# A change to a kernel

A Trainium2 kernel in raw Bass. Each change is traced through the code before it is run; then its result is given, and at the end why.

## The inputs

From the reference program:

~~~python
kernel_name = 'mk_vit_tower_cls_d1_tok_img1024_r4_d450f7'
~~~

The reference program's inputs, by name, type and shape:

~~~text
x: float32 [128, 3, 224, 224]
cls_tok: float32 [1, 1, 256]
L0_tok_W: float32 [256, 768]
L0_tok_b: float32 [256]
L0_attn_W_DQ: float32 [128, 16]
L0_attn_W_UQ: float32 [16, 128]
L0_attn_W_DKV: float32 [256, 16]
L0_attn_W_UKV: float32 [32, 256]
L0_attn_W_QR: float32 [64, 16]
L0_attn_W_KR: float32 [64, 16]
L0_attn_W_O: float32 [16, 16]
L0_attn_q_norm_w: float32 [16]
L0_attn_k_norm_w: float32 [16]
L0_ffn_cn_w1: float32 [256, 256]
L0_ffn_cn_b1: float32 [256]
L0_ffn_cn_w2: float32 [256, 128]
L0_ffn_cn_b2: float32 [128]
L0_ffn_cn_w3: float32 [128, 64]
L0_ffn_cn_b3: float32 [64]
L0_ffn_cn_w4: float32 [64, 1]
L0_ffn_cn_b4: float32 [1]
L0_ffn_gc_w1: float32 [256, 128]
L0_ffn_gc_b1: float32 [128]
L0_ffn_gc_w2: float32 [128, 64]
L0_ffn_gc_b2: float32 [64]
L0_ffn_gc_w3: float32 [64, 1]
L0_ffn_gc_b3: float32 [1]
L0_ffn_adaptive_range: float32 [1]
~~~

## The kernel

This version passes the check below. Parts that the changes do not touch are left out, as marked.

~~~python
from contextlib import ExitStack
import concourse.bass as bass
from concourse import mybir
F32 = mybir.dt.float32
BF16 = mybir.dt.bfloat16
F32R = mybir.dt.float32r
ALU = mybir.AluOpType
ACT = mybir.ActivationFunctionType
AX = mybir.AxisListType
P = 128
D = 256
FT = D // P
H = 16
HD = D // H
SLOT = 32
# ... lines 16 to 21 left out
Q, K, V, R = range(4)
def build(nc, a, out):
    B, _, KT, NP = a["x"].shape
    T = NP + 1
    TS = [P, T - P]
    T1 = TS[1]
    TE = T + T % 2
# ... lines 29 to 36 left out
    with ctx:
        def sb(name, shape, dt=F32):
            return ctx.enter_context(nc.sbuf_tensor(name, shape, dt))
        def sem(name):
            return ctx.enter_context(nc.semaphore(name))
        ps = ctx.enter_context(nc.psum_tensor("ps", [P, 8, 512], F32))
# ... lines 43 to 47 left out
        ident = sb("ident", [P, P])
        ident_b = sb("ident_b", [P, P], BF16)
        ident_r = sb("ident_r", [P, P], F32R)
        pair_sel = sb("pair_sel", [P, H // 2], F32R)
        parity = sb("parity", [P, 2])
        mask0 = sb("mask0", [P, 4, P], BF16)
        mask1 = sb("mask1", [P, 2, E1], BF16)
# ... lines 55 to 86 left out
        xb = sb("xb", [P, 2, KT, T])
        h = sb("h", [P, 4, 2, D])
        h1 = sb("h1", [P, 2, 2, D])
        st = sb("st", [P, 2, 6])
        mv = sb("mv", [P, 2, 2])
        ve = sb("ve", [P, 2, 1])
# ... lines 93 to 99 stand in the diff
        rs = sb("rs", [P, 2, 2 * H])
        xh = sb("xh", [P, 2, 2 * H])
        y2 = sb("y2", [P, 2, 2 * H])
        rms = sb("rms", [P, 2, 2 * H])
        mx = sb("mx", [P, 2, H])
        p0 = sb("p0", [P, 4, 4, T])
        p1 = sb("p1", [P, 4, 4, T1])
        ctxT = sb("ctxT", [P, HG, T])
        rden = sb("rden", [P, 2, H])
        att = sb("att", [P, 2, D])
        mv2 = sb("mv2", [P, 2, 4, 2])
        with ExitStack() as first:
            def sb0(name, shape, dt=F32):
                return first.enter_context(nc.sbuf_tensor(name, shape, dt))
# ... lines 114 to 120 stand in the diff
        hl = sb("hl", [P, 2, 2, 2, D])
        hk = sb("hk", [P, 2, 2, 2, D])
# ... lines 123 to 126 left out
        X = sb("X", [P, 2, 3, FT, N2])
# ... lines 128 to 134 left out
        a3 = sb("a3", [F3, 2, N2])
        th = sb("th", [P, 2, N2])
# ... lines 137 to 148 stand in the diff
        s_cv = sem("dve_constants")
        s_pw = sem("weight_products_ready")
        s_pwc = sem("weight_products_copied")
        x_loaded = [sem("x_loaded0"), sem("x_loaded1")]
        h1_stored = [sem("h1_stored0"), sem("h1_stored1")]
        tok_done = sem("tok_done")
        h_ready = sem("h_ready")
# ... lines 156 to 161 left out
        hnT_ready = sem("hnT_ready")
        qkv_done = sem("qkv_done")
        qkv_ready = sem("qkv_ready")
# ... lines 165 to 176 left out
        q2_ready = sem("q2_ready")
        k2_ready = sem("k2_ready")
        mxP_ready = sem("mxP_ready")
        k_ready = sem("k_ready")
        qk_transposed = sem("qk_transposed")
        qT_ready = sem("qT_ready")
        kT_ready = sem("kT_ready")
        qZ_loaded = sem("q_padded")
        kZ_loaded = [sem("k_padded_pairs0_3"), sem("k_padded_pairs4_7")]
        s_done = sem("scores_done")
        s_max = sem("scores_max")
        mx_transposed = sem("mx_transposed")
        t_done = sem("scoresT_done")
        e_done = sem("exp_done")
        m_done = sem("masked")
        pv_done = sem("pv_done")
        ctx0_ready = sem("ctx0_ready")
        ctx1_ready = sem("ctx1_ready")
        ctx_transposed = sem("ctx_transposed")
        rden_done = sem("rden_done")
        att_ready = sem("att_ready")
# ... lines 198 to 224 left out
        small_w = [
# ... lines 226 to 241 left out
            (gc_b1[:], a["gc_b1"].rearrange("(p o) -> p o", o=1)),
            (gc_b2[:], a["gc_b2"].rearrange("(p o) -> p o", o=1)),
# ... lines 244 to 263 stand in the diff
        def _(sp):
            for dst, src in small_w:
                sp.dma_start(dst, src).then_inc(s_w, 16)
            sp.wait_ge(s_w, N_W - 16)
            sp.dma_start(tok_add[0:1, 0, :], a["cls"]).then_inc(s_w, 16)
            def load_x(m, par):
                sp.dma_start(xb[:, par, :, 1:T], a["x"][m]).then_inc(x_loaded[par], 16)
            def store_h1(m, par):
                sp.wait_ge(h1_ready, m * 2 + 1)
                sp.dma_start(h1_dram[m, 0:P, :], h1[:, par, 0, :]).then_inc(h1_stored[par], 16)
                sp.wait_ge(h1_ready, m * 2 + 2)
                sp.dma_start(h1_dram[m, P:T, :], h1[0:T1, par, 1, :]).then_inc(h1_stored[par], 16)
            load_x(0, 0)
            load_x(1, 1)
            sp.wait_ge(s_cv, 1)
            sp.wait_ge(s_pwc, 5)
            for n in range(8):
                sp.dma_start(w_qkv[HD * n:HD * n + HD, :, n, :], small[:, :, :]).then_inc(s_blk, 16)
            sp.wait_ge(s_cv, N_CV)
            def pad(dst, src, pairs_, s):
# ... lines 284 to 308 stand in the diff
                for t in range(2):
                    src = h1_dram[:, t * P:t * P + TS[t], :].rearrange("(g n) p d -> g p n d", n=2)
                    sp.dma_start(dst[0:TS[t], c, t, :, :], src[i * 2 + c]).then_inc(s[c], 16)
# ... lines 312 to 340 left out
        def _(pool):
# ... lines 342 to 368 left out
            def select(m, i):
                wait(e_done, m * 12 + 3 * i + 2)
                v = p0[:, i, :, 0:P]
                g.affine_select(out=v, in_=v, compare_op=ALU.is_ge, fill=0.0, base=0,
                                pattern=[[0, HG], [1, P]], channel_multiplier=-1).then_inc(m_done, 1)
                wait(e_done, m * 12 + 3 * i + 3)
                v = p1[:T1, i, :, :]
                g.affine_select(out=v, in_=v, compare_op=ALU.is_ge, fill=0.0, base=0,
                                pattern=[[0, HG], [1, T1]], channel_multiplier=-1).then_inc(m_done, 1)
            def residual(m, r):
                for t in range(2):
                    M = TS[t]
                    pool.wait_ge(att_ready, m * 2 + t + 1)
                    if later(m, 2):
# ... lines 383 to 404 stand in the diff
                pool.wait_ge(ve2_done[c], i + 1)
                g.tensor_tensor(rstd2[:, c, :], ve2[:, c, :], power[:, 0:4], ALU.pow).then_inc(rstd2_done[c], 1)
            with pool.Fori(0, PAIRS) as i:
# ... lines 408 to 410 left out
        def _(act):
            s = nc.scalar
# ... lines 413 to 419 stand in the diff
                                 ps[:, (b0, b1)[jj], 0:2 * TE].rearrange("p (a b) -> p a b", b=TE)[:, :, 0:T],
                                 ACT.Exp).then_inc(e_done, 1)
                act.wait_ge(t_done, m * 12 + 3 * i + 3)
                s.activation(p1[:T1, i, :, :], ps[:T1, b2, 0:4 * E1].rearrange("p (a b) -> p a b", b=E1)[:, :, 0:T1],
                             ACT.Exp).then_inc(e_done, 1)
            def hnT_copy(m, t):
                act.wait_ge(hnT_done, m * 2 + t + 1)
# ... lines 427 to 438 stand in the diff
                act.wait_ge(ss_ready, n)
                s.activation(ls[:M, t, :], ss[:M, t, :], ACT.Ln, bias=rms_eps[:M, 0:1], scale=1.0 / HD)\
# ... lines 441 to 495 stand in the diff
                    copy(X[:, c, 0, f, :], ps[:, 4 * c + f, 0:N2]).then_inc(x_ready[c], 1)
            def gnet(i, c, l):
                act.wait_ge(g_done[c], i * 3 + l + 1)
                if l == 0:
                    s.activation(ga1[:, c, :], ps[:G1, 4 * c + 3, 0:2], ACT.Gelu, bias=gc_b1[:, 0:1],
                                 scale=1.0 / T).then_inc(g_ready[c], 1)
# ... lines 502 to 563 left out
        def _(dve):
            v = nc.vector
            v.memset(w_qkv[:], 0.0).then_inc(s_cv, 1)
            v.memset(qkv[:], 0.0).then_inc(s_cv, 1)
            v.memset(xb[:, :, :, 0:1], 0.0).then_inc(s_cv, 1)
            v.memset(mxP[:].bitcast(F32), 0.0).then_inc(s_cv, 1)
            v.memset(qZ[:].bitcast(F32), 0.0).then_inc(s_cv, 1)
# ... lines 571 to 581 stand in the diff
            v.tensor_copy(ident_b[:], ident[:]).then_inc(s_cv, 1)
            v.tensor_copy(ident_r[:], ident[:]).then_inc(s_cv, 1)
            v.tensor_tensor(pair_sel[:], ident[:, 0:H:2], ident[:, 1:H:2], ALU.add).then_inc(s_cv, 1)
            v.tensor_reduce(parity[:], ident[:, 0:H].rearrange("p (j c) -> p c j", c=2), AX.X, ALU.add).then_inc(s_cv, 1)
# ... lines 586 to 613 left out
            def hn_apply(m, par, t):
                M = TS[t]
                dve.wait_ge(rstd_done, m * 2 + t + 1)
                v.tensor_scalar(hn[:M, t, :], h[:M, par, t, :], mv[:M, t, 0:1], rstd[:M, t, :],
                                ALU.subtract, ALU.mult).then_inc(hn_ready, 1)
# ... lines 619 to 632 stand in the diff
                v.tensor_scalar(xh[:M, t, :], ss[:M, t, :], -0.5 / HD, -0.5 * RMS_EPS, ALU.mult, ALU.add)\
                 .then_inc(xh_ready, 1)
                dve.wait_ge(rs_ready, n)
                y = rs[:M, t, :]
                v.tensor_tensor(y2[:M, t, :], y, y, ALU.mult).then_inc(y2_ready, 1)
                dve.wait_ge(xh_ready, n)
                dve.wait_ge(y2_ready, n)
                v.tensor_tensor(y2[:M, t, :], y2[:M, t, :], xh[:M, t, :], ALU.mult).then_inc(y2x_ready, 1)
                dve.wait_ge(y2x_ready, n)
# ... lines 642 to 669 stand in the diff
                v.tensor_copy(ctxT[:, 2 * jj:2 * jj + 2, :], ps[:, W[jj], 0:N2].rearrange("p (a b) -> p a b", b=T))\
                 .then_inc(done, 1)
            def attend(m):
                for t in range(2):
                    M = TS[t]
                    c = ps[:M, CB[t], :].rearrange("p (h d) -> p h d", d=SLOT)
                    dve.wait_ge(ctx_transposed, m * 2 + t + 1)
                    v.reciprocal(rden[:M, t, :], c[:, :, HD]).then_inc(rden_done, 1)
                    dve.wait_ge(rden_done, m * 2 + t + 1)
                    if later(m, 1):
                        dve.wait_ge(h1_ready, m * 2 + t - 1)
                    r = rden[:M, t, :].rearrange("p (h o) -> p h o", o=1).to_broadcast([M, H, HD])
                    v.tensor_tensor(att[:M, t, :].rearrange("p (h d) -> p h d", d=HD), c[:, :, 0:HD], r,
# ... lines 683 to 733 stand in the diff
                    t, n = divmod(k, 2)
                    v.bn_stats(st2[:TS[t], c, k, :], hl[:TS[t], c, t, n, :]).then_inc(bn2_done[c], 1)
                dve.wait_ge(bn2_done[c], i * 4 + 4).then_inc(dve_waits, 1)
                for k in range(4):
                    M = TS[k // 2]
# ... lines 739 to 756 left out
            def update(i, c, cyc, first):
                n = i * CYCLES + cyc + 1
                old, new = X[:, c, state(cyc)], X[:, c, state(cyc + 1)]
# ... lines 760 to 823 left out
        def _(pe):
            t_ = nc.tensor
            pe.wait_ge(s_w, N_W)
            t_.matmul(ps[:HD, 0, 0:HD], wdq[:], wuqT[:], start=True, stop=True).then_inc(s_pw, 1)
            for c in range(2):
                mm = t_.matmul(ps[:HD, 1, 0:HD], wdkv[:, c, :], wukvT[:, c, 0:HD], start=c == 0, stop=c == 1)
            mm.then_inc(s_pw, 1)
            for c in range(2):
                mm = t_.matmul(ps[:HD, 2, 0:HD], wukvT[:, c, HD:2 * HD], wdkv[:, c, :], start=c == 0, stop=c == 1)
# ... lines 833 to 839 left out
            def tok(m, par, t, ks):
                M = TS[t]
                for k in ks:
                    mm = t_.matmul(ps[:M, W[t], 0:D], xb[:, par, k, t * P:t * P + M], w_tok[:, k, :],
                                   start=k == 0, stop=k == KT - 1)
                if KT - 1 in ks:
                    mm.then_inc(tok_done, 1)
# ... lines 847 to 853 stand in the diff
                pe.wait_ge(hn_ready, m * 2 + t + 1)
                for f in range(FT):
                    mm = t_.transpose(ps[:, HB[t], f * T + t * P:f * T + t * P + M],
                                      hn[:M, t, f * P:f * P + P], ident[:M, :M])
# ... lines 858 to 872 stand in the diff
                                   pair_sel[:, j:j + 1].to_broadcast([P, M]), mxP[:, :, queries],
                                   start=False, stop=last)
                    if last:
# ... lines 876 to 883 stand in the diff
                    products(*first[x_])
                if i == 0:
                    pe.wait_ge(mxP_ready, m * 2 + 2)
                for x_ in range(2):
                    less_max(*first[x_], True)
                if i > 1:
                    pe.wait_ge(e_done, n - 3)
                for x_ in range(2):
# ... lines 892 to 908 stand in the diff
                for j2 in range(2):
                    h = 2 * (2 * b + j2)
                    for t in range(2):
                        M = (P, E1)[t]
                        mm = t_.transpose(ps[:, banks[b], j2 * TE + t * P:j2 * TE + t * P + M].bitcast(F32R),
                                          x2[:M, t, h:h + 2, :, :].rearrange("p h s d -> p (h s d)"),
                                          ident_r[:M, :M])
                mm.then_inc(qk_transposed, 1)
            def ctx_transpose(m, t):
                M = TS[t]
                for j in range(4):
# ... lines 920 to 1042 stand in the diff
                    for k in range(4):
                        t, n = divmod(k, 2)
                        M = TS[t]
                        mm = t_.transpose(ps[:, 4 * c + f, n * T + t * P:n * T + t * P + M],
                                          hn2[:M, c, k, f * P:f * P + P], ident[:M, :M])
                    mm.then_inc(x_done[c], 1)
            def gnet(i, c, l):
                b = 4 * c + 3
                if l == 0:
                    pe.wait_ge(gsum_ready[c], i + 1)
                    for f in range(FT):
                        mm = t_.matmul(ps[:G1, b, 0:2], gc_w1[:, f, :], gsum[:, c, f, :], start=f == 0,
                                       stop=f == FT - 1)
                else:
                    pe.wait_ge(g_ready[c], i * 3 + l)
                    mm = t_.matmul(ps[:G2, b, 0:2], gc_w2[:], ga1[:, c, :], start=True, stop=True) if l == 1 else \
                        t_.matmul(ps[:, b, 0:2], gc_w3r[:], ga2[:, c, :], start=True, stop=True)
                mm.then_inc(g_done[c], 1)
            def layer(i, c, cyc, l, prev=True, nxt=True):
                n = (i * CYCLES + cyc) * 5
                last = cyc == CYCLES - 1
                if l == 0:
                    if last and nxt:
                        pe.wait_ge(x_ready[c], i * 2 + 4)
                    for f in range(FT):
# ... lines 1068 to 1071 left out
                        for mt in range(2):
                            mm = t_.matmul(ps[:, 4 * c + mt, 0:N2], cn_w1[:, f, mt * P:mt * P + P],
# ... lines 1074 to 1145 left out
def kernel(**inputs):
# ... lines 1147 to 1152 left out
    B, C, Hh, Ww = x.shape
    S = 16
    gh, gw = Hh // S, Ww // S
    KT = C * S * S // P
# ... lines 1157 to 1184 left out
~~~

## The check

Each version is built for the chip and then run in the instruction-level simulator with its race detector on. The run must end, and the outputs must be finite and agree with the reference within bounds. A version can fail by a data race, a semaphore race, a deadlock, NaN or inf, wrong values, a read of memory that it has not written, or a refusal by the build. The simulator fills memory that was never written with NaN and refuses most reads of bytes that still belong to an earlier tile.

## Change 1, to the kernel above

~~~diff
--- before.py
+++ after.py
@@ -93,7 +93,7 @@
         rstd = sb("rstd", [P, 2, 1])
         hn = sb("hn", [P, 2, D])
         hnT = sb("hnT", [P, FT, T])
-        qkv = sb("qkv", [P, 2, 2, 4, H, SLOT])
+        qkv = sb("qkv", [P, 4, 2, 4, H, HD + 1])
         sq = sb("sq", [P, 2, 2, H, HD])
         ss = sb("ss", [P, 2, 2 * H])
         ls = sb("ls", [P, 2, 2 * H])
@@ -114,7 +114,7 @@
             q2 = sb0("q2", [P, 2, H, 4, HD], F32R)
             k2 = sb0("k2", [P, 2, H, 4, HD], F32R)
             qT = sb0("qT", [P, H // 2, TE], F32R)
-            kT = sb0("kT", [P, H // 2, TE], F32R)
+            kT = sb0("kT", [P, 2, H // 2, TE], F32R)
             qZ = sb0("qZ", [P, 2, H // 2, TE], F32R)
             kZ = sb0("kZ", [P, 2, H // 2, TE], F32R)
             mxP = sb0("mxP", [P, 2, TE], F32R)
@@ -137,12 +137,13 @@
         base = sb("base", [P, 2, FT, N2])
         u0 = sb("u0", [P, 2, N2])
         u1 = sb("u1", [P, 2, N2])
-        SB, SA, TT, TK, W = (1, 2), 0, (3, 4), 5, (6, 7)
-        SETS = ((SB[0], SB[1], SA), (TT[0], TT[1], TK))
-        KB = (TT[0], TT[1], TK, SB[0])
-        QB = (SB[1], SA, TT[0], TT[1])
-        HB = (SB[1], SA)
-        CB = (TK, SB[0])
+        SETS = ((0, 1, 2), (3, 4, 5))
+        RING = (0, 1, 2, 3)
+        W = (6, 7)
+        KB, QB = (3, 4, 0, 1), (2, 3, 4, 5)
+        HB = (4, 5)
+        PB = ((4, 6), (7, 5))
+        MB, CB = 0, (1, 2)
         s_w = sem("weights_loaded")
         s_blk = sem("qkv_blocks_loaded")
         s_cp = sem("pool_constants")
@@ -244,20 +245,18 @@
             (gc_b3[:, 0:1], a["gc_b3"].partition_broadcast(P)),
             (ar[:], a["ar"].partition_broadcast(P)),
         ]
-        N_CV = 19
+        N_CV = 21
         N_W = 16 * (len(small_w) + 1)
-        def images(step):
-            step(-1, 3, False, False, True)
-            step(0, 0, False, True, True)
-            step(1, 1, True, True, True)
-            step(2, 2, True, True, True)
-        def more_images(eng, step):
-            with eng.Fori(0, (B - 4) // 4) as i:
+        def images(eng, step):
+            for n in range(-1, 7):
+                step(n, n % 4)
+            with eng.Fori(0, (B - 8) // 4) as i:
                 for r in range(4):
-                    step(i * 4 + 3 + r, (3 + r) % 4, True, True, True)
-            step(B - 1, 3, True, True, False)
-            step(B, 0, True, False, False)
-            step(B + 1, 1, False, False, False)
+                    step(i * 4 + 7 + r, (3 + r) % 4)
+            for n in range(B - 1, B + 3):
+                step(n, n % 4)
+        def there(m):
+            return not isinstance(m, int) or 0 <= m < B
         def later(m, n):
             return not isinstance(m, int) or m >= n
         @block.sync
@@ -284,25 +283,29 @@
                 for c in range(2):
                     rows = slice(c * P // 2, c * P // 2 + P // 2)
                     sp.dma_start(dst[rows, c, pairs_, :].bitcast(F32), src[rows, pairs_, :].bitcast(F32)).then_inc(s, 16)
-            def step(n, r, old, new, nxt):
-                par = r % 2
-                if later(n, 2):
-                    store_h1(n - 2, par)
-                if new:
+            def step(n, r):
+                par = 1 - r % 2
+                if there(n - 3):
+                    store_h1(n - 3, par)
+                if there(n - 1):
                     for half in range(2):
-                        sp.wait_ge(kT_ready, n * 4 + 2 * half + 2)
-                        pad(kZ, kT, slice(4 * half, 4 * half + 4), kZ_loaded[half])
-                    sp.wait_ge(qT_ready, n * 4 + 4)
+                        sp.wait_ge(kT_ready, n * 4 + 2 * half - 2)
+                        pad(kZ, kT[:, par], slice(4 * half, 4 * half + 4), kZ_loaded[half])
+                    if there(n - 2):
+                        sp.wait_ge(t_done, n * 12 - 12)
+                    else:
+                        sp.wait_ge(qT_ready, n * 4)
                     pad(qZ, qT, slice(0, H // 2), qZ_loaded)
-                if nxt and not (isinstance(n, int) and n + 3 >= B):
+                if there(n + 3):
                     sp.wait_ge(tok_done, n * 2 + 4)
-                    load_x(n + 3, 1 - par)
-            images(step)
+                    load_x(n + 3, par)
+            for n in range(-1, 3):
+                step(n, n % 4)
             with sp.Fori(0, (B - 8) // 4) as i:
                 for r in range(4):
-                    step(i * 4 + 3 + r, (3 + r) % 4, True, True, True)
-            for n in range(B - 5, B + 2):
-                step(n, n % 4, n <= B, n < B, n < B - 1)
+                    step(i * 4 + 3 + r, (3 + r) % 4)
+            for n in range(B - 5, B + 3):
+                step(n, n % 4)
             for par in range(2):
                 sp.wait_ge(h1_stored[par], 16 * B + 1)
             def load2(dst, i, c, s):
@@ -383,22 +386,22 @@
                         pool.wait_ge(h1_stored[r % 2], m * 16 - 16 * (r % 2) + 1)
                     g.tensor_tensor(h1[:M, r % 2, t, :], h[:M, r, t, :], att[:M, t, :], ALU.add)\
                      .then_inc(h1_ready, 1)
-            def step(n, r, old, new, nxt):
-                if later(n, 2):
-                    residual(n - 2, (r + 2) % 4)
-                if old:
-                    select(n - 1, 0)
-                    select(n - 1, 1)
-                if nxt:
+            def step(n, r):
+                if there(n - 3):
+                    residual(n - 3, (r + 1) % 4)
+                if there(n - 2):
+                    select(n - 2, 0)
+                    select(n - 2, 1)
+                if there(n + 1):
                     norm(n + 1, 0)
-                if old:
-                    select(n - 1, 2)
-                    select(n - 1, 3)
-                if nxt:
+                if there(n - 2):
+                    select(n - 2, 2)
+                if there(n + 1):
                     norm(n + 1, 1)
+                if there(n - 2):
+                    select(n - 2, 3)
             pool.wait_ge(s_w, N_W)
-            images(step)
-            more_images(pool, step)
+            images(pool, step)
             def norm2(i, c):
                 wait(mv2_ready[c], i * 4 + 4)
                 g.tensor_scalar(ve2[:, c, :], mv2[:, c, :, 1], LN_EPS, None, ALU.add).then_inc(ve2_done[c], 1)
@@ -413,7 +416,7 @@
             def copy(o, i_):
                 return s.activation(o, i_, ACT.Copy)
             def exps(m, i):
-                b0, b1, b2 = SETS[1 - i % 2]
+                b0, b1, b2 = SETS[i % 2]
                 for jj in range(2):
                     act.wait_ge(t_done, m * 12 + 3 * i + jj + 1)
                     s.activation(p0[:, i, 2 * jj:2 * jj + 2, :],
@@ -427,12 +430,12 @@
                 a, b = t * P, t * P + TS[t]
                 copy(hnT[:, :, a:b], ps[:, HB[t], 0:N2].rearrange("p (f n) -> p f n", f=FT)[:, :, a:b])\
                     .then_inc(hnT_ready, 1)
-            def qkv_copy(m, par, t, f):
-                M = TS[t]
-                bank = ps[:M, W[f], :].rearrange("p (s h d) -> p s h d", s=4, d=HD)
+            def qkv_copy(m, r, t, f):
+                M = TS[t]
+                bank = ps[:M, PB[t][f], :].rearrange("p (s h d) -> p s h d", s=4, d=HD)
                 act.wait_ge(qkv_done, m * 4 + 2 * t + f + 1)
                 s.activation(sq[:M, t, :, 8 * f:8 * f + 8, :], bank[:, Q:K + 1], ACT.Square).then_inc(sq_ready, 1)
-                copy(qkv[:M, par, t, :, 8 * f:8 * f + 8, 0:HD], bank).then_inc(qkv_ready, 1)
+                copy(qkv[:M, r, t, :, 8 * f:8 * f + 8, 0:HD], bank).then_inc(qkv_ready, 1)
             def rms(m, t):
                 M = TS[t]
                 n = m * 2 + t + 1
@@ -441,55 +444,57 @@
                  .then_inc(ls_ready, 1)
                 act.wait_ge(ls_ready, n)
                 s.activation(rs[:M, t, :], ls[:M, t, :], ACT.Exp, scale=-0.5).then_inc(rs_ready, 1)
-            def q_high_part(m, par, t):
+            def q_high_part(m, r, t):
                 M = TS[t]
                 act.wait_ge(qk_normed, m * 2 + t + 1)
-                x_ = qkv[:M, par, t, Q, :, 0:HD].rearrange("p h (o d) -> p h o d", o=1)
+                x_ = qkv[:M, r, t, Q, :, 0:HD].rearrange("p h (o d) -> p h o d", o=1)
                 copy(q2[:M, t, :, 0:3:2, :], x_.to_broadcast([M, H, 2, HD])).then_inc(q_high, 1)
-            def kT_copy(m, b):
+            def kT_copy(m, par, b):
                 act.wait_ge(qk_transposed, m * 8 + b + 1)
-                copy(kT[:, 2 * b:2 * b + 2, :], ps[:, KB[b], 0:2 * TE].rearrange("p (a b) -> p a b", b=TE))\
+                copy(kT[:, par, 2 * b:2 * b + 2, :], ps[:, KB[b], 0:2 * TE].rearrange("p (a b) -> p a b", b=TE))\
                     .then_inc(kT_ready, 1)
             def qT_copy(m, b):
                 act.wait_ge(qk_transposed, m * 8 + 4 + b + 1)
                 copy(qT[:, 2 * b:2 * b + 2, :], ps[:, QB[b], 0:2 * TE].rearrange("p (a b) -> p a b", b=TE))\
                     .then_inc(qT_ready, 1)
-            def step(n, r, old, new, nxt):
-                par = r % 2
-                if new:
-                    qkv_copy(n, par, 0, 0)
-                    qkv_copy(n, par, 0, 1)
-                    qkv_copy(n, par, 1, 0)
-                    qkv_copy(n, par, 1, 1)
-                if old:
-                    exps(n - 1, 0)
-                if new:
+            def step(n, r):
+                if there(n - 1):
+                    for b in range(4):
+                        kT_copy(n - 1, 1 - r % 2, b)
+                if there(n):
                     rms(n, 0)
-                if old:
-                    exps(n - 1, 1)
-                if new:
+                if there(n - 1):
+                    if there(n - 2):
+                        act.wait_ge(qZ_loaded, n * 32 - 32)
+                    qT_copy(n - 1, 0)
+                    qT_copy(n - 1, 1)
+                if there(n):
                     rms(n, 1)
-                if old:
-                    exps(n - 1, 2)
-                if new:
-                    q_high_part(n, par, 0)
-                if old:
-                    exps(n - 1, 3)
-                if new:
-                    q_high_part(n, par, 1)
-                    for b in range(4):
-                        kT_copy(n, b)
-                    for b in range(4):
-                        qT_copy(n, b)
-                if nxt:
+                if there(n - 1):
+                    qT_copy(n - 1, 2)
+                    qT_copy(n - 1, 3)
+                if there(n - 2):
+                    exps(n - 2, 0)
+                    exps(n - 2, 1)
+                if there(n):
+                    q_high_part(n, r, 0)
+                if there(n - 2):
+                    exps(n - 2, 2)
+                if there(n):
+                    q_high_part(n, r, 1)
+                if there(n - 2):
+                    exps(n - 2, 3)
+                if there(n + 1):
                     hnT_copy(n + 1, 0)
                     hnT_copy(n + 1, 1)
+                    for t in range(2):
+                        for f in range(2):
+                            qkv_copy(n + 1, (r + 1) % 4, t, f)
             s.add_instruction(mybir.InstLoadActFuncSet(name=nc.get_next_instruction_name(), ins=[], outs=[],
                                                        engine=s.engine, act_func_set_id=LN_EXP_SET))
             act.wait_ge(s_cv, N_CV)
             act.wait_ge(s_cp, 10)
-            images(step)
-            more_images(act, step)
+            images(act, step)
             def x_copy(i, c):
                 for f in range(FT):
                     act.wait_ge(x_done[c], i * 2 + f + 1)
@@ -571,11 +576,13 @@
             v.memset(kZ[:].bitcast(F32), 0.0).then_inc(s_cv, 1)
             v.memset(q2[:].bitcast(F32), 0.0).then_inc(s_cv, 1)
             v.memset(k2[:].bitcast(F32), 0.0).then_inc(s_cv, 1)
+            for b in W:
+                v.memset(ps[:, b, :], 0.0).then_inc(s_cv, 1)
             dve.wait_ge(s_cv, 2)
             v.memset(qkv[:, :, :, V, :, HD:HD + 1].rearrange("p a t h o -> p (a t) h o"), 1.0).then_inc(s_cv, 1)
             dve.wait_ge(s_w, N_W)
             v.tensor_scalar(wq_row[:], wq_row[:], float(HD) ** -0.5, None, ALU.mult).then_inc(s_cv, 1)
-            dve.wait_ge(s_cv, 10)
+            dve.wait_ge(s_cv, 12)
             v.tensor_tensor(wk_row[:], wk_row[:], wq_row[:], ALU.mult).then_inc(s_cv, 1)
             dve.wait_ge(s_cp, 10)
             v.memset(mv2[:], 1.0).then_inc(s_cv, 1)
@@ -619,14 +626,14 @@
             def mxT_copy(m):
                 dve.wait_ge(mx_transposed, m + 1)
                 for c in range(2):
-                    v.tensor_scalar(mxP[:H, c, 0:T], ps[:H, SA, 0:T], parity[:H, c:c + 1], None, ALU.mult)\
+                    v.tensor_scalar(mxP[:H, c, 0:T], ps[:H, MB, 0:T], parity[:H, c:c + 1], None, ALU.mult)\
                      .then_inc(mxP_ready, 1)
             def rms_sum(m, t):
                 M = TS[t]
                 dve.wait_ge(sq_ready, m * 4 + 2 * t + 2)
                 v.tensor_reduce(ss[:M, t, :], sq[:M, t].rearrange("p s h d -> p (s h) d"), AX.X, ALU.add)\
                  .then_inc(ss_ready, 1)
-            def rms_mul(m, par, t):
+            def rms_mul(m, r_, t):
                 M = TS[t]
                 n = m * 2 + t + 1
                 dve.wait_ge(ss_ready, n)
@@ -642,28 +649,30 @@
                 v.scalar_tensor_tensor(rms[:M, t, :], y2[:M, t, :], 1.5, y, ALU.add, ALU.mult)\
                  .then_inc(rms_ready, 1)
                 dve.wait_ge(rms_ready, n)
-                qk = qkv[:M, par, t, Q:K + 1, :, 0:HD]
+                qk = qkv[:M, r_, t, Q:K + 1, :, 0:HD]
                 r = rms[:M, t, :].rearrange("p (s h o) -> p s h o", s=2, o=1).to_broadcast([M, 2, H, HD])
                 v.tensor_tensor(qk, qk, r, ALU.mult).then_inc(qk_normed, 1)
-            def k_sum(m, par, t):
+            def k_sum(m, r, t):
                 M = TS[t]
                 n = m * 2 + t + 1
                 dve.wait_ge(qk_normed, n)
-                k = qkv[:M, par, t, K, :, 0:HD]
+                k = qkv[:M, r, t, K, :, 0:HD]
                 wk = wk_row[:M, :].rearrange("p (o d) -> p o d", o=1).to_broadcast([M, H, HD])
                 v.tensor_tensor(k, k, wk, ALU.mult).then_inc(kw_done, 1)
                 dve.wait_ge(kw_done, n)
-                v.tensor_tensor(k, k, qkv[:M, par, t, R, :, 0:HD], ALU.add).then_inc(k_ready, 1)
+                v.tensor_tensor(k, k, qkv[:M, r, t, R, :, 0:HD], ALU.add).then_inc(k_ready, 1)
                 dve.wait_ge(k_ready, n)
+                if t == 0 and there(m - 1):
+                    dve.wait_ge(qk_transposed, m * 8 - 4)
                 k4 = k.rearrange("p h (o d) -> p h o d", o=1).to_broadcast([M, H, 2, HD])
                 v.tensor_copy(k2[:M, t, :, 0:2, :], k4).then_inc(k_high, 1)
                 dve.wait_ge(k_high, n)
                 v.tensor_tensor(k2[:M, t, :, 2, :], k, k2[:M, t, :, 0, :].bitcast(F32), ALU.subtract)\
                  .then_inc(k2_ready, 1)
-            def q_low_part(m, par, t):
+            def q_low_part(m, r, t):
                 M = TS[t]
                 dve.wait_ge(q_high, m * 2 + t + 1)
-                v.tensor_tensor(q2[:M, t, :, 1, :], qkv[:M, par, t, Q, :, 0:HD], q2[:M, t, :, 0, :].bitcast(F32),
+                v.tensor_tensor(q2[:M, t, :, 1, :], qkv[:M, r, t, Q, :, 0:HD], q2[:M, t, :, 0, :].bitcast(F32),
                                 ALU.subtract).then_inc(q2_ready, 1)
             def ctx_copy(m, jj, done):
                 dve.wait_ge(pv_done, m * 2 + jj + 1)
@@ -683,51 +692,54 @@
                                     ALU.mult).then_inc(att_ready, 1)
             def maxima(m, i):
                 n = m * 12 + 3 * i
-                b0, b1, b2 = SETS[i % 2]
+                b0, b1, b2 = (RING[(3 * i + u) % 4] for u in range(3))
                 dve.wait_ge(s_done, n + 1)
-                v.tensor_reduce(mx[:, 0, 4 * i:4 * i + 4], ps[:, b2, :].rearrange("p (a b) -> p a b", b=P),
+                v.tensor_reduce(mx[:, 0, 4 * i:4 * i + 4], ps[:, b0, :].rearrange("p (a b) -> p a b", b=P),
                                 AX.X, ALU.max, negate=True).then_inc(s_max, 1)
-                for jj in range(2):
+                for jj, b in enumerate((b1, b2)):
                     dve.wait_ge(s_done, n + 2 + jj)
                     v.tensor_reduce(mx[:T1, 1, 4 * i + 2 * jj:4 * i + 2 * jj + 2],
-                                    ps[:T1, (b0, b1)[jj], 0:2 * TE].rearrange("p (a b) -> p a b", b=TE),
+                                    ps[:T1, b, 0:2 * TE].rearrange("p (a b) -> p a b", b=TE),
                                     AX.X, ALU.max, negate=True).then_inc(s_max, 1)
-            def step(n, r, old, new, nxt):
-                par, xr = r % 2, (r + 1) % 4
-                if later(n, 2):
-                    attend(n - 2)
-                if old:
-                    for i in range(4):
-                        maxima(n - 1, i)
-                    mxT_copy(n - 1)
-                if new:
+            def step(n, r):
+                xr = (r + 1) % 4
+                if there(n - 3):
+                    attend(n - 3)
+                if there(n):
                     rms_sum(n, 0)
                     rms_sum(n, 1)
-                if nxt:
+                    rms_mul(n, r, 0)
+                    k_sum(n, r, 0)
+                if there(n + 1):
                     embed(n + 1, xr, 0)
                     stats(n + 1, xr, 0)
-                if new:
-                    rms_mul(n, par, 0)
-                    k_sum(n, par, 0)
-                    rms_mul(n, par, 1)
-                    k_sum(n, par, 1)
-                if nxt:
+                if there(n):
+                    rms_mul(n, r, 1)
+                    k_sum(n, r, 1)
+                if there(n + 1):
                     hn_apply(n + 1, xr, 0)
-                if new:
-                    q_low_part(n, par, 0)
-                if nxt:
+                if there(n):
+                    q_low_part(n, r, 0)
+                if there(n + 1):
                     embed(n + 1, xr, 1)
                     stats(n + 1, xr, 1)
-                if new:
-                    q_low_part(n, par, 1)
-                if old:
-                    ctx_copy(n - 1, 0, ctx0_ready)
-                if nxt:
+                if there(n):
+                    q_low_part(n, r, 1)
+                if there(n - 1):
+                    maxima(n - 1, 0)
+                if there(n + 1):
                     hn_apply(n + 1, xr, 1)
-                if old:
-                    ctx_copy(n - 1, 1, ctx1_ready)
-            images(step)
-            more_images(dve, step)
+                if there(n - 2):
+                    ctx_copy(n - 2, 0, ctx0_ready)
+                if there(n - 1):
+                    maxima(n - 1, 1)
+                if there(n - 2):
+                    ctx_copy(n - 2, 1, ctx1_ready)
+                if there(n - 1):
+                    maxima(n - 1, 2)
+                    maxima(n - 1, 3)
+                    mxT_copy(n - 1)
+            images(dve, step)
             def stats2(i, c):
                 dve.wait_ge(hl_loaded[c], i * 32 + 32)
                 for k in range(4):
@@ -847,7 +859,7 @@
             def mx_transpose(m):
                 for t in range(2):
                     M = TS[t]
-                    mm = t_.transpose(ps[:H, SA, t * P:t * P + M], mx[:M, t, :], ident[:M, :M])
+                    mm = t_.transpose(ps[:H, MB, t * P:t * P + M], mx[:M, t, :], ident[:M, :M])
                 mm.then_inc(mx_transposed, 1)
             def hn_transpose(m, t):
                 M = TS[t]
@@ -858,15 +870,15 @@
                 mm.then_inc(hnT_done, 1)
             def project(m, t, f):
                 M = TS[t]
-                t_.matmul(ps[:M, W[f], :], hnT[:, f, t * P:t * P + M],
+                t_.matmul(ps[:M, PB[t][f], :], hnT[:, f, t * P:t * P + M],
                           w_qkv[:].rearrange("p s h d -> p (s h d)"), start=True, stop=True).then_inc(qkv_done, 1)
-            def scoresT(m, i):
+            def scoresT(m, par, i):
                 n = m * 12 + 3 * i
-                b0, b1, b2 = SETS[1 - i % 2]
+                b0, b1, b2 = SETS[i % 2]
                 def products(b, x_, j, keys, queries):
                     M, N = keys.stop - keys.start, queries.stop - queries.start
                     t_.matmul(ps[:M, b, x_ * 2 * N:x_ * 2 * N + 2 * N].rearrange("p (a b) -> p a b", b=N),
-                              kT[:, j, keys], qZ[:, :, j, queries], start=x_ == 0, stop=False)
+                              kT[:, par, j, keys], qZ[:, :, j, queries], start=x_ == 0, stop=False)
                 def less_max(b, x_, j, keys, queries, last):
                     M, N = keys.stop - keys.start, queries.stop - queries.start
                     mm = t_.matmul(ps[:M, b, x_ * 2 * N:x_ * 2 * N + 2 * N].rearrange("p (a b) -> p a b", b=N),
@@ -876,8 +888,6 @@
                         mm.then_inc(t_done, 1)
                 first = [(b, 0, 2 * i + x_, slice(0, P), slice(0, TE)) for x_, b in enumerate((b0, b1))]
                 second = [(b2, x_, 2 * i + x_, slice(P, T), slice(P, TE)) for x_ in range(2)]
-                if i == 0:
-                    pe.wait_ge(qZ_loaded, m * 32 + 32)
                 for x_ in range(2):
                     if i > 1:
                         pe.wait_ge(e_done, n - 5 + x_)
@@ -892,17 +902,17 @@
                     products(*second[x_])
                 for x_ in range(2):
                     less_max(*second[x_], x_ == 1)
-            def pv(m, par, jj):
+            def pv(m, r, jj):
                 pe.wait_ge(m_done, m * 8 + 4 * jj + 4)
                 for j2 in range(2):
                     j = 2 * jj + j2
                     for i in range(4):
                         t_.matmul(ps[SLOT * i:SLOT * i + HD + 1, W[jj], j2 * T:j2 * T + T],
-                                  qkv[:, par, 0, V, 4 * j + i, 0:HD + 1], p0[:, j, i, :], start=True, stop=False,
+                                  qkv[:, r, 0, V, 4 * j + i, :], p0[:, j, i, :], start=True, stop=False,
                                   tile_position=(0, SLOT * i))
                     for i in range(4):
                         mm = t_.matmul(ps[SLOT * i:SLOT * i + HD + 1, W[jj], j2 * T + P:j2 * T + T],
-                                       qkv[:T1, par, 1, V, 4 * j + i, 0:HD + 1], p1[:T1, j, i, :], start=False, stop=True,
+                                       qkv[:T1, r, 1, V, 4 * j + i, :], p1[:T1, j, i, :], start=False, stop=True,
                                        tile_position=(0, SLOT * i))
                 mm.then_inc(pv_done, 1)
             def qk_transpose(x2, banks, b):
@@ -920,123 +930,133 @@
                     mm = t_.transpose(ps[:M, CB[t], j * P:j * P + P], ctxT[:, j, t * P:t * P + M], ident[:, :])
                 mm.then_inc(ctx_transposed, 1)
             def scores(m, i):
-                n = m * 12 + 3 * i
-                b0, b1, b2 = SETS[i % 2]
-                if i > 1:
-                    pe.wait_ge(s_max, n - 5)
-                for x_ in range(2):
-                    j = 2 * i + x_
-                    t_.matmul(ps[:, b2, x_ * 2 * P:x_ * 2 * P + 2 * P].rearrange("p (a b) -> p a b", b=P),
-                              qT[:, j, 0:P], kZ[:, :, j, 0:P], start=x_ == 0, stop=False)
-                t_.matmul(ps[:, b2, :], ident_b[:], mask0[:].rearrange("p a b -> p (a b)"), start=False, stop=True)\
-                  .then_inc(s_done, 1)
-                for jj, b in enumerate((b0, b1)):
-                    if i > 1:
-                        pe.wait_ge(s_max, n - 4 + jj)
-                    bank = ps[:T1, b, 0:2 * TE].rearrange("p (a b) -> p a b", b=TE)
-                    j = 2 * i + jj
-                    t_.matmul(bank, qT[:, j, P:T], kZ[:, :, j, :], start=True, stop=False)
-                    t_.matmul(bank[:, :, P:TE], ident_b[:T1, :T1], mask1[:T1], start=False, stop=True)\
-                      .then_inc(s_done, 1)
-            def step(n, r, old, new, nxt):
-                o, x, par, xpar = n - 1, n + 1, r % 2, 1 - r % 2
+                for u in range(3):
+                    use = 3 * i + u
+                    b = RING[use % 4]
+                    if use >= 4:
+                        pe.wait_ge(s_max, m * 12 + use - 3)
+                    if u == 0:
+                        for x_ in range(2):
+                            j = 2 * i + x_
+                            t_.matmul(ps[:, b, x_ * 2 * P:x_ * 2 * P + 2 * P].rearrange("p (a b) -> p a b", b=P),
+                                      qT[:, j, 0:P], kZ[:, :, j, 0:P], start=x_ == 0, stop=False)
+                        t_.matmul(ps[:, b, :], ident_b[:], mask0[:].rearrange("p a b -> p (a b)"),
+                                  start=False, stop=True).then_inc(s_done, 1)
+                    else:
+                        j = 2 * i + u - 1
+                        bank = ps[:T1, b, 0:2 * TE].rearrange("p (a b) -> p a b", b=TE)
+                        t_.matmul(bank, qT[:, j, P:T], kZ[:, :, j, :], start=True, stop=False)
+                        t_.matmul(bank[:, :, P:TE], ident_b[:T1, :T1], mask1[:T1], start=False, stop=True)\
+                          .then_inc(s_done, 1)
+            def step(n, r):
+                m, o, x = n - 1, n - 2, n + 1
+                xpar = 1 - r % 2
                 def embed_part(t, part):
-                    tok(x, xpar, t, (2 * part, 2 * part + 1))
-                if new:
-                    if isinstance(n, int) and n == 0:
-                        pe.wait_ge(s_blk, 128)
-                    pe.wait_ge(hnT_ready, n * 2 + 1)
-                    project(n, 0, 0)
-                    project(n, 0, 1)
-                    pe.wait_ge(hnT_ready, n * 2 + 2)
-                if old:
-                    if later(n, 2):
-                        pe.wait_ge(att_ready, n * 2 - 2)
+                    if there(x):
+                        if part == 0:
+                            if t == 0:
+                                pe.wait_ge(x_loaded[xpar], x * 8 + 16 - 8 * xpar)
+                            if there(n):
+                                pe.wait_ge(qkv_ready, n * 4 + 2 + t)
+                        tok(x, xpar, t, (2 * part, 2 * part + 1))
+                if there(m):
+                    pe.wait_ge(k2_ready, n * 2)
+                    qk_transpose(k2, KB, 0)
+                    if there(n):
+                        pe.wait_ge(qkv_ready, n * 4 + 1)
+                    qk_transpose(k2, KB, 1)
+                embed_part(0, 0)
+                if there(m):
+                    if there(o):
+                        pe.wait_ge(mxP_ready, n * 2 - 2)
+                    qk_transpose(k2, KB, 2)
+                    if there(n - 3):
+                        pe.wait_ge(att_ready, n * 2 - 4)
+                    qk_transpose(k2, KB, 3)
+                elif there(n - 3):
+                    pe.wait_ge(att_ready, n * 2 - 4)
+                embed_part(0, 1)
+                if there(m):
+                    pe.wait_ge(q2_ready, n * 2)
+                    qk_transpose(q2, QB, 0)
+                    pe.wait_ge(kT_ready, n * 4 - 3)
+                    qk_transpose(q2, QB, 1)
+                embed_part(0, 2)
+                if there(m):
+                    pe.wait_ge(kT_ready, n * 4 - 2)
+                    qk_transpose(q2, QB, 2)
+                    if there(n):
+                        pe.wait_ge(qkv_ready, n * 4 + 4)
+                    qk_transpose(q2, QB, 3)
+                elif there(n):
+                    pe.wait_ge(qkv_ready, n * 4 + 4)
+                if there(o):
+                    if there(m):
+                        pe.wait_ge(kT_ready, n * 4)
+                        pe.wait_ge(qT_ready, n * 4 - 3)
+                    pe.wait_ge(qZ_loaded, n * 32 - 32)
+                    scoresT(o, r % 2, 0)
+                embed_part(1, 0)
+                if there(o):
+                    if there(m):
+                        pe.wait_ge(qT_ready, n * 4)
+                    scoresT(o, r % 2, 1)
+                embed_part(1, 1)
+                if there(o):
+                    scoresT(o, r % 2, 2)
+                embed_part(1, 2)
+                if there(o):
+                    scoresT(o, r % 2, 3)
+                if there(m):
+                    if there(o):
+                        pe.wait_ge(e_done, n * 12 - 15)
                     pe.wait_ge(qT_ready, n * 4)
                     pe.wait_ge(kZ_loaded[0], n * 32)
-                    scores(o, 0)
-                    scores(o, 1)
-                if new:
-                    pe.wait_ge(qkv_ready, n * 4 + 1)
-                    project(n, 1, 0)
-                if old:
+                    scores(m, 0)
+                if there(o):
+                    pe.wait_ge(e_done, n * 12 - 12)
+                if there(x):
+                    hn_transpose(x, 0)
+                if there(m):
+                    scores(m, 1)
+                if there(o):
+                    if there(x):
+                        pe.wait_ge(h_ready, x * 2 + 1)
+                    pv(o, (r + 2) % 4, 0)
+                if there(x):
+                    hn_transpose(x, 1)
+                if there(o):
+                    if there(x):
+                        pe.wait_ge(h_ready, x * 2 + 2)
+                    pv(o, (r + 2) % 4, 1)
+                if there(m):
                     pe.wait_ge(kZ_loaded[1], n * 32)
-                    scores(o, 2)
-                if new:
-                    pe.wait_ge(qkv_ready, n * 4 + 2)
-                    project(n, 1, 1)
-                if old:
-                    scores(o, 3)
-                if nxt:
-                    pe.wait_ge(x_loaded[xpar], x * 8 + 16 - 8 * xpar)
-                    if new:
-                        pe.wait_ge(qkv_ready, n * 4 + 3)
-                    embed_part(0, 0)
-                if old:
+                    scores(m, 2)
+                if there(x):
+                    if isinstance(n, int) and n == -1:
+                        pe.wait_ge(s_blk, 128)
+                    pe.wait_ge(hnT_ready, x * 2 + 1)
+                    project(x, 0, 0)
+                    if there(o):
+                        pe.wait_ge(ctx0_ready, n - 1)
+                    project(x, 0, 1)
+                if there(m):
+                    scores(m, 3)
+                if there(x):
+                    pe.wait_ge(hnT_ready, x * 2 + 2)
+                    if there(o):
+                        pe.wait_ge(ctx1_ready, n - 1)
+                    project(x, 1, 0)
+                    project(x, 1, 1)
+                if there(m):
                     pe.wait_ge(s_max, n * 12)
-                    mx_transpose(o)
-                if nxt:
-                    embed_part(0, 1)
-                if old:
-                    scoresT(o, 0)
-                if nxt:
-                    embed_part(0, 2)
-                if old:
-                    scoresT(o, 1)
-                if nxt:
-                    if new:
-                        pe.wait_ge(qkv_ready, n * 4 + 4)
-                    embed_part(1, 0)
-                if old:
-                    scoresT(o, 2)
-                if nxt:
-                    embed_part(1, 1)
-                if old:
-                    scoresT(o, 3)
-                if nxt:
-                    embed_part(1, 2)
-                if new:
-                    pe.wait_ge(k2_ready, n * 2 + 2)
-                    if old:
-                        pe.wait_ge(e_done, n * 12 - 3)
-                    qk_transpose(k2, KB, 0)
-                    qk_transpose(k2, KB, 1)
-                    qk_transpose(k2, KB, 2)
-                    if old:
-                        pe.wait_ge(e_done, n * 12)
-                    qk_transpose(k2, KB, 3)
-                if old:
-                    if nxt:
-                        pe.wait_ge(h_ready, x * 2 + 1)
-                    elif new:
-                        pe.wait_ge(qkv_ready, n * 4 + 4)
-                    pv(o, xpar, 0)
-                if new:
-                    pe.wait_ge(q2_ready, n * 2 + 2)
-                    qk_transpose(q2, QB, 0)
-                    qk_transpose(q2, QB, 1)
-                if old:
-                    if nxt:
-                        pe.wait_ge(h_ready, x * 2 + 2)
-                    pv(o, xpar, 1)
-                if new:
-                    pe.wait_ge(kT_ready, n * 4 + 2)
-                    qk_transpose(q2, QB, 2)
-                    qk_transpose(q2, QB, 3)
-                if nxt:
-                    if new:
-                        pe.wait_ge(qT_ready, n * 4 + 2)
-                    hn_transpose(x, 0)
-                    hn_transpose(x, 1)
-                if old:
-                    if new:
-                        pe.wait_ge(kT_ready, n * 4 + 4)
-                    pe.wait_ge(ctx0_ready, n)
-                    pe.wait_ge(ctx1_ready, n)
+                    mx_transpose(m)
+                if there(o):
+                    pe.wait_ge(ctx0_ready, n - 1)
+                    pe.wait_ge(ctx1_ready, n - 1)
                     ctx_transpose(o, 0)
                     ctx_transpose(o, 1)
-            images(step)
-            more_images(pe, step)
+            images(pe, step)
             def x_transpose(i, c):
                 pe.wait_ge(hn2_ready[c], i * 4 + 4)
                 for f in range(FT):
~~~

### Trace

1. Hunks in order:
- `qkv` becomes `[P, 4, 2, 4, H, HD + 1]`.
- `kT` gains a parity axis.
- PSUM map: `SETS`, `RING`, `W`, `KB`, `QB`, `HB`, `PB`, `MB`, `CB`.
- `N_CV` goes 19 to 21; `images`/`there` replace the flag stepping.
- SP `step`: store n-3, pads for n-1, load n+3.
- Pool `step`: residual n-3, select n-2, norm n+1.
- ACT: `exps` set order, `qkv_copy` into slot r, `kT_copy` with parity, new order.
- DVE: memset of banks 6 and 7, `s_cv` 12, `mxT_copy` from `MB`, `k_sum` wait, `maxima` on the ring, new order.
- PE: `project` into `PB`, `scoresT` parity, `pv`, `scores` ring, new `step`.

2. Constants. DVE does 8 memsets, then 2 new ones, then the V memset and `wq_row`: 12, matching `dve.wait_ge(s_cv, 12)`. The total grows by 2, matching 21. `wait_ge(s_cv, 2)` still covers `qkv`, the second memset. A VectorE fp32 memset in PSUM is legal.

3. Space. `qkv` goes from 2·2·4·16·32·4 = 32768 B to 4·2·4·16·17·4 = 34816 B, and `kT` adds 8·TE·4 B. Left-out allocations prevent a total. The V slice's `(a t)` still merges, since strides are 8·16·17 and 4·16·17 elements.

4. Trips. General engines run -1..6, then 7..B-2, then B-1..B+2. SP runs -1..2, 3..B-6, B-5..B+2. Both cover every step once, with r = n mod 4. Symbolic n is at least 7 (SP: 3), so n-3 is at least 0, and n+3 reaches at most B-3 in SP's loop.

5. K transposes of m = n-1, banks 3, 4, 0, 1. Bank 3: the previous step waited for all maxima and exponents. Bank 4 holds project(n,0,0); `qkv_ready, n * 4 + 1` closes it. Bank 0 holds the transposed maxima of n-2; `mxP_ready, n * 2 - 2`. Bank 1 holds the context of n-3; `att_ready, n * 2 - 4`. All counts equal the needed images.

6. Q transposes, banks 2, 3, 4, 5. Bank 2 is covered by the same att wait, bank 3 by `kT_ready, n * 4 - 3`, bank 4 by `n * 4 - 2`, bank 5 (project t1 f1) by `qkv_ready, n * 4 + 4`. Each matches the copy order t0f0→4, t0f1→6, t1f0→7, t1f1→5.

7. Token banks. Bank 6 needs 4n+2, bank 7 needs 4n+3: `n * 4 + 2 + t`. `pv` then waits `h_ready`, and projections wait `ctx0_ready`/`ctx1_ready` at n-1, the count for o = n-2. At n = B-1 there is no x, but 4n+4 was already waited.

8. Does scoresT(o,0) overwrite bank 0 at n = B+1, where the explicit `mxP_ready` line is skipped until after the products? The `elif` waits att_ready 2B-2, produced by attend(B-2) in DVE step B+1, after mxT_copy(B-1) in step B. The Trainium skill states that VectorE's queue is strict FIFO, and `mxT_copy` precedes attend's producers there. Closed.

9. Score ring. Use 4 needs use 0 reduced: `s_max, m * 12 + use - 3` is 1; use 11 needs 8, use 7's maximum. Banks 0..2 come from set 0, exps(o,2) complete at 12(n-2)+9 = `n * 12 - 15`. Bank 3 is first used by scores(m,1), after `n * 12 - 12`. Banks 0, 1, 2 of mx and ctx transposes follow `s_max, n * 12`.

10. Single buffers. `qT` is overwritten after `qZ_loaded, n * 32 - 32`, two 16-count DMAs per image through n-2. The `qZ` pad waits t_done 12(n-1); PE reached that only after `qT_ready, n * 4`, so the pad's source is ready too. `kT` parity: image m writes 1 - r%2, scoresT(o) reads r%2. `k2` is guarded by `m * 8 - 4`; `q2` by ACT's earlier qT copies, which need all Q transposes of n-1.

11. `qkv` slot: copy of n+1 reuses n-3's slot; pv(n-3) ran in PE step n-1, before the `qkv_done` that ACT awaits. `sq` is reread only before `qk_normed`, which ACT awaits in `q_high_part`. `mxP` is rewritten only after `mx_transposed`, issued behind scoresT(o).

12. `h` has four slots. Step n of DVE runs embed(n+1, xr), slot (n+1)%4; Pool's residual(n-3, (r+1)%4) reads that same slot in its step n. For t = 1, hn_apply(n+1,0) awaits `rstd_done`, which Pool raises after residual. For t = 0 no printed wait between attend and embed reaches residual(n-3,0): the `sq_ready`, `rs_ready` and `qk_transposed` chains carry no Pool work of this step. Does embed itself wait? Its body stands in lines 586 to 613, left out. `attend` does carry an explicit `dve.wait_ge(h1_ready, m * 2 + t - 1)` of this kind, so the semaphore for it exists. The point stays undecided from the printed lines.

13. Deadlock trial, middle n. PE's K transposes need DVE attend(n-3), first in its step. ACT's kT copies and rms need those transposes and rms_sum. `k_sum` needs only K transposes. embed(n+1,0) needs tok after the Q transposes. scoresT(o,0) needs qT copy 0, following rms(n,0). select(o,0..1) then norm(n+1,0) need exps 0 and 1. scoresT(o,2) needs exps(o,0). maxima(m,0) lets scores(m,1) go on; pv(o,0) precedes ctx_copy(o,0), then maxima(m,1) frees scores(m,2). No cycle appears.

14. Uninitialised rows. `pv` writes 17 of each 32 partitions, while `ctx_copy` reads all 128. Bank 7 now gets only T1 rows from token and projection work; `v.memset(ps[:, b, :], 0.0)` for both W banks fills the rest. The PE-side `s_cv` wait is among left-out lines.

15. Weighing. Bank reuse, semaphore counts, first and last trips and step order all close. The riskiest access is embed(n+1,0) into the `h` slot that residual(n-3,0) reads; its guard would lie in unseen embed lines, and no printed line proves a fault. If anything fails, a data race there comes first. Forecast: more likely a pass.

Verdict before the run: it passes the check (chance of passing: 62 in 100).

### Result

The version passed the check. It also gave the right result on a Trainium2 chip.

## Why change 1 passed

A near version failed with a data race:

~~~text
RaceCondition: Single-core race (core 0)
WRITE(qT) without proper synchronization with prior op READ(qT) that updates q_padded to 16, but this WRITE only waited on q_padded >= 0. The prior op is SDMA packets on HWDGE queue of SP (qSPDynamicHW) engines 0,1,2,3,4,5,6,7,8,9,10,11,12,13,14,15 (#44 on engine 0).
Prior Instruction I-105 :  SP DMACopy wait:S[qT_ready]>=4 out=[dt.float32@qZ_set:[[3168, 64], [1, 1584]]] in=[dt.float32@qT_set:[[1584, 64], [1, 1584]]] queue=qSPDynamicHW mode=Copy oob_is_err=True cce_op=AluOpType.bypass single_packet=False ant_dge_precooked=False  update:S[q_padded]+=16
[cut]
~~~

From that version to this one:

~~~diff
--- before.py
+++ after.py
@@ -246,12 +246,12 @@
             (ar[:], a["ar"].partition_broadcast(P)),
         ]
-        N_CV = 19
+        N_CV = 21
         N_W = 16 * (len(small_w) + 1)
         def images(eng, step):
-            for n in range(-1, 3):
+            for n in range(-1, 7):
                 step(n, n % 4)
-            with eng.Fori(0, (B - 4) // 4) as i:
+            with eng.Fori(0, (B - 8) // 4) as i:
                 for r in range(4):
-                    step(i * 4 + 3 + r, (3 + r) % 4)
+                    step(i * 4 + 7 + r, (3 + r) % 4)
             for n in range(B - 1, B + 3):
                 step(n, n % 4)
@@ -465,4 +465,6 @@
                     rms(n, 0)
                 if there(n - 1):
+                    if there(n - 2):
+                        act.wait_ge(qZ_loaded, n * 32 - 32)
                     qT_copy(n - 1, 0)
                     qT_copy(n - 1, 1)
@@ -575,9 +577,11 @@
             v.memset(q2[:].bitcast(F32), 0.0).then_inc(s_cv, 1)
             v.memset(k2[:].bitcast(F32), 0.0).then_inc(s_cv, 1)
+            for b in W:
+                v.memset(ps[:, b, :], 0.0).then_inc(s_cv, 1)
             dve.wait_ge(s_cv, 2)
             v.memset(qkv[:, :, :, V, :, HD:HD + 1].rearrange("p a t h o -> p (a t) h o"), 1.0).then_inc(s_cv, 1)
             dve.wait_ge(s_w, N_W)
             v.tensor_scalar(wq_row[:], wq_row[:], float(HD) ** -0.5, None, ALU.mult).then_inc(s_cv, 1)
-            dve.wait_ge(s_cv, 10)
+            dve.wait_ge(s_cv, 12)
             v.tensor_tensor(wk_row[:], wk_row[:], wq_row[:], ALU.mult).then_inc(s_cv, 1)
             dve.wait_ge(s_cp, 10)
~~~

The riskiest point is `qT`, which has one buffer. SP copies image n-2 out of it by DMA while ACT, in step n, writes image n-1 into it.

In the kernel before the change, PE waited `pe.wait_ge(qZ_loaded, m * 32 + 32)` at the head of `scoresT`, ahead of the next image's Q transposes. ACT's `qT_copy` waits for those transposes, so it was ordered behind the DMA. Now the Q transposes of n-1 stand before `pe.wait_ge(qZ_loaded, n * 32 - 32)`, and that chain is gone.

ACT's own `act.wait_ge(qZ_loaded, n * 32 - 32)` replaces it. Two DMAs of 16 for each of the n-1 images through n-2 give 32(n-1).

The near version lacks this line. Its message says that a write to `qT` waited only for `q_padded >= 0`, while I-105, the SP read of `qT` waiting `qT_ready>=4`, raises it to 16. I-105 is image 0's first half, so the write is likely ACT's `qT_copy` for image 1 in step n = 2, where the new line asks for 32.

The rule comes from the message and from the Trainium skill's DMA page: only the full completion count shows that a transfer has finished.

The trace in hindsight. The forecast was right. Step 10 decided it: it quotes the `qZ_loaded` wait and recounts 32 per image through n-2.

Step 13 is false where it says "embed(n+1,0) needs tok after the Q transposes". `embed_part(0, 2)` stands after Q transposes 0 and 1 and before 2 and 3, so only two of the four come first. The no-cycle conclusion survives this.

Step 15 ranks the `h` slot as riskiest, but the near run broke at `qT`. Steps 12 and 15 rest on the left-out `embed` body, and step 14's closing rests on a left-out PE wait. The pass settles both doubts for the simulator, and the chip run gave the right result.

To carry over. When a pipeline change moves a producer's matmuls or transposes ahead of a wait on a DMA's semaphore, look for every later writer of that DMA's source which was ordered only through that wait, and check that it is still ordered behind the DMA's completion, as here by its own wait for the full count.
